# A change to a kernel

A Trainium2 kernel in raw Bass. Each change is traced through the code before it is run; then its result is given, and at the end why.

## The inputs

From the reference program:

~~~python
kernel_name = 'mk_gps_d2_gnn_r8_4cd7da'
~~~

The reference program's inputs, by name, type and shape:

~~~text
x: float32 [1024, 512]
src: int32 [33792]
dst: int32 [33792]
edge_attr_64: float32 [33792, 64]
L0_gnn_Wq: float32 [512, 512]
L0_gnn_bq: float32 [512]
L0_gnn_Wk: float32 [512, 512]
L0_gnn_bk: float32 [512]
L0_gnn_Wv: float32 [512, 512]
L0_gnn_bv: float32 [512]
L0_mix_w_qkv: float32 [512, 1536]
L0_mix_w_out: float32 [512, 512]
L0_mix_b_out: float32 [512]
L0_ffn_switch_w: float32 [16, 512]
L0_ffn_switch_b: float32 [16]
L0_ffn_expert_w: float32 [16, 512, 512]
L0_ffn_expert_b: float32 [16, 512]
L1_gnn_u: float32 [1, 16]
L1_gnn_W1: float32 [576, 1024]
L1_gnn_b1: float32 [1024]
L1_gnn_W2: float32 [1024, 512]
L1_gnn_b2: float32 [512]
L1_mix_base_centers: float32 [8, 16, 64]
L1_mix_center_deltas: float32 [8, 16, 64]
L1_mix_log_scales: float32 [8, 16]
L1_mix_log_amps: float32 [8, 16]
L1_mix_movement_scale_param: float32 [1]
L1_mix_temperature: float32 [1]
L1_mix_qkv_w: float32 [1536, 512]
L1_mix_out_w: float32 [512, 512]
L1_ffn_router_w: float32 [64, 512]
L1_ffn_w1: float32 [256, 512]
L1_ffn_b1: float32 [256]
L1_ffn_w2: float32 [512, 256]
L1_ffn_b2: float32 [512]
~~~

## The kernel

This version passes the check below. Parts that the changes do not touch are left out, as marked.

~~~python
from contextlib import ExitStack
import numpy as np
import concourse.bass as bass
from concourse import mybir
F32 = mybir.dt.float32
F32R = mybir.dt.float32r
I32 = mybir.dt.int32
BF16 = mybir.dt.bfloat16
U32 = mybir.dt.uint32
U16 = mybir.dt.uint16
ALU = mybir.AluOpType
ACT = mybir.ActivationFunctionType
AX = mybir.AxisListType.X
P = 128
N = 1024
D = 512
T = N // P
C = D // P
HALF = N // 2
TH = T // 2
EDGES = 33792
EK = 8
CHUNK = P * EK
NCH = EDGES // CHUNK
EA = 64
SCATTERS = EDGES // P
BATCH = 12
EXPERTS = 16
CAP = int(1.2 * N / EXPERTS)
SLOTS = EXPERTS * CAP
WRING = 6
E2 = 64
CAP2 = 512
HID = 1024
FFN = 256
HEADS = 8
PAIRS = HEADS // 2
HD = D // HEADS
SPLATS = 16
KROWS = 3 * SPLATS
MROWS = KROWS + 2
EPS = 1e-5
NEG = -1000000.0
BIG = 3.0e38
ATT_SCALE = float(1.0 / np.sqrt(np.float32(D)))
MIX_SCALE = 1.0 / float(np.sqrt(HD)) / N
K_ID, K_TRI, K_IOTA, K_ONE = 0, 128, 256, 384
K_TOK, K_REV16, K_REV64, K_LOQ, K_LOK, K_LO8, K_CUP, K_CDN, K_NHI = 512, 520, 536, 600, 601, 602, 610, 643, 676
K_COLS = 684
# ... lines 50 to 61 left out
    t[:, K_LO8:K_LO8 + T] = P * np.arange(T)[None, :]
    t[:, K_NHI:K_NHI + T] = -(P * np.arange(T)[None, :] + P - 1)
    t[:, K_CUP:K_CUP + NCH] = 1 + np.arange(NCH)[None, :]
    t[:, K_CDN:K_CDN + NCH] = NCH - np.arange(NCH)[None, :]
    return t
def plan_jobs():
    jobs = []
    turn = [0]
    def add(*name, bank=None):
        if bank is None:
            bank = turn[0] % 8
            turn[0] += 1
        jobs.append((name, bank))
    for t in range(T):
        add("xT", 0, t, bank=t % 4)
    for m in range(C):
        add("G", m, bank=4 + m)
    add("span", bank=0)
    add("spanT", bank=1)
    for m in range(C):
        add("GK", m)
    add("VK")
    for m in range(C):
        add("M", m)
    for m in range(C):
        add("B", m)
    add("U")
    add("R")
    for m in range(C):
        add("A", m)
    for th in range(2):
        for c in range(C):
            add("Q", c, th)
    for n in range(T + 1):
        if n < T:
            add("seg", n)
        if n > 0:
            add("segT", n - 1)
    for it in range(T):
        for jh in range(2):
            add("S", it, jh)
    for t in range(T):
        add("V", t)
    for t in range(T):
        add("PT", t, 0, bank=2 * (t % 2))
        add("PT", t, 1, bank=2 * (t % 2) + 1)
        add("AV", t, bank=4 + t % 2)
    turn[0] = 0
    for t in range(T):
        add("xT", 1, t)
    add("lT", 0, 0)
    add("lT", 0, 1)
    add("rt0")
    add("cum0")
    add("tot0")
    for e in range(EXPERTS + 1):
        if e < EXPERTS:
            add("eT", e, bank=4 + e % 2)
        if e > 0:
            add("eY", e - 1, bank=6 + (e - 1) % 2)
    turn[0] = 0
    add("aggT", 0)
    add("aggT", 1)
    for t in range(T):
        add("xT", 2, t)
    for hh in range(2):
        for th in range(2):
            for m in range(C):
                add("H", hh, th, m)
            for t in range(TH):
                add("HW", hh, th, t)
# ... lines 133 to 189 left out
WEIGHTS = [("mWk", 1, None), ("mWv", 3, None), ("mWo", 1, ("GK", 3)), ("mWqT", 3, ("VK",)),
# ... lines 191 to 194 left out
ROW_LOADS = [(0, 2), (2, 8), (8, 16)]
GROUPS = [((0, 2), (2, 4), (4, 6), (6, 8)), ((0, 4), (4, 7), (7, 8)), ((0, 4), (4, 8)), ((0, 4), (4, 7), (7, 8))]
def build(nc, a):
# ... lines 198 to 200 left out
    bank_of = dict(jobs)
# ... lines 202 to 213 left out
    with ExitStack() as ctx:
        def sb(name, shape, dt=F32):
            return ctx.enter_context(nc.sbuf_tensor(name, shape, dt))
        def f32(ap):
            return ap[:].bitcast(F32)
        def sem(name):
            return ctx.enter_context(nc.semaphore(name))
        xn = sb("xn", [P, T, D])
        arena = sb("arena", [P, max(NCH * EK * EA, 4 * T * D + 6 * P)])
        wraw = sb("wraw", [P, 2, C * D])
        slot = [sb(f"slot{i}", [P, 2, C, D], F32R) for i in range(4)]
        xT = [sb(f"xT{i}", [P, 2, C, HALF], F32R) for i in range(2)]
        kst = sb("kst", [P, K_COLS])
        dstf = sb("dstf", [P, NCH, EK])
        key = sb("key", [P, SCATTERS], U32)
        rowa = sb("rowa", [P, D])
        rowb = sb("rowb", [P, D])
        agg = sb("agg", [P, T, EA])
        cols = sb("cols", [P, 176])
        keyring = sb("keyring", [P, 2, BATCH], U32)
        zero16 = sb("zero16", [P, 1], U16)
        spans = sb("spans", [P, 2, NCH])
        plan = sb("plan", [1, 2, T], I32)
        idx = sb("idx", [P, 2, T], U32)
        bank = ctx.enter_context(nc.psum_tensor("bank", [P, 8, 512], F32))
        iota = kst[:, K_IOTA:K_IOTA + P]
        ident = kst[:, K_ID:K_ID + P]
        tri = kst[:, K_TRI:K_TRI + P]
        ones = kst[:, K_ONE:K_ONE + P]
        zero_row = kst[0:1, K_TRI:K_TRI + 1].bitcast(BF16)[:, 0:1].to_broadcast([1, P])
        one_row = kst[0:1, K_ONE:K_ONE + 2 * P].bitcast(BF16)
        edges = arena[:, 0:NCH * EK * EA].rearrange("p (c k d) -> p c k d", k=EK, d=EA)
        AW = T * D
        xres = arena[:, 0:AW].rearrange("p (t d) -> p t d", t=T)
        scores = arena[:, AW:3 * AW].rearrange("p (t j) -> p t j", t=T)
        nadj = arena[:, 3 * AW:4 * AW].bitcast(U16).rearrange("p (t j) -> p t j", t=T)
        ering = arena[:, AW:AW + WRING * C * D].rearrange("p (w c d) -> p w c d", w=WRING, c=C)
        gath = arena[:, AW:2 * AW].rearrange("p (t d) -> p t d", t=T)
        aggT = arena[0:EA + 1, 2 * AW:2 * AW + N]
        w1e = arena[0:EA + 1, 2 * AW + N:2 * AW + 2 * N]
        vone = arena[:, AW:AW + T * HEADS * (HD + 1)].rearrange("p (t h m) -> p t h m", t=T, h=HEADS)
        otmp = arena[0:HD + 1, 3 * AW - 2 * N:3 * AW].rearrange("p (r i) -> p r i", r=2)
        pring = arena[:, 3 * AW:4 * AW].rearrange("p (r i) -> p r i", r=4)
        tail = arena[:, 4 * AW:4 * AW + 6 * P].rearrange("p (r t e) -> p r t e", r=6, t=T)
        big6 = arena[:, AW:AW + 8 * D].rearrange("p (r t e) -> p r t e", r=8, t=T)
        onehot = xn[:, 0:2, :].rearrange("p k (t n) -> p k t n", n=P)
        ecopy = xn[:, 2:4, :][:, :, 0:4 * (EA + 1)].rearrange("p k (t d) -> p k t d", t=4)
        seg = xn[0:EA + 1, 4, 0:2 * P].rearrange("p (r n) -> p r n", r=2)
        qsq = xn[:, :, :].rearrange("p (r v a) d -> p r v (a d)", r=2, v=2)
        staging = [wraw[:, 0, :], wraw[:, 1, :]] + [xn[:, TH * i:TH * (i + 1), :].rearrange("p t d -> p (t d)") for i in range(2)]
        xb = [f32(slot[2 + e // 8])[0:CAP, e % 8 // C, e % C, :] for e in range(EXPERTS)]
        eb = [wraw[0:CAP, r % 2, r // 2 * D:(r // 2 + 1) * D] for r in range(4)]
        ey = [wraw[0:CAP, r, 2 * D:3 * D] for r in range(2)]
        xbT = [wraw[:, r, 3 * D:3 * D + C * CAP].rearrange("p (c s) -> p c s", c=C) for r in range(2)]
        srci = wraw[:, 1, 0:SCATTERS].bitcast(I32)
        dsti = wraw[:, 1, SCATTERS:2 * SCATTERS].bitcast(I32)
        dstc = wraw[:, 1, 2 * SCATTERS:3 * SCATTERS].bitcast(I32)
        cblk = agg[:, :, :].rearrange("p (c a) e -> p c (a e)", c=PAIRS)
        onesblk = kst[:, K_IOTA:K_IOTA + P]
        mneg = [agg[0:2 * T, 2 * v:2 * v + 2, :].rearrange("p a e -> p (a e)").bitcast(F32R) for v in range(2)]
        wdump = agg[:, :, :].rearrange("p t e -> p (t e)")
        ctr = dstf[:, :, :].rearrange("p c k -> p (c k)")[:, 0:3 * PAIRS * SPLATS].rearrange(
            "p (v c s) -> p v c s", v=3, c=PAIRS)
        stat = cols[:, 0:48].rearrange("p (t s) -> p t s", t=T)
        mv = cols[:, 48:64].rearrange("p (t s) -> p t s", t=T)
        rstd = cols[:, 64:72]
        c_a, c_b, c_c, c_d, c_e, c_f, c_g, c_h = (cols[:, 72 + 8 * i:80 + 8 * i] for i in range(8))
        ucol = cols[:, 136:140]
        bbcol = cols[:, 140:141]
        bqc, bkc = cols[:, 144:148], cols[:, 148:152]
        rcol = cols[:, 152:160]
        f1c = cols[:, 168:170]
        tmpc = cols[:, 170:172]
        sbrow = sb("sbrow", [P, EXPERTS])
        swT = sb("swT", [P, C, EXPERTS])
        swP = sb("swP", [P, 2, C, EXPERTS], F32R)
        rwP = slot[3][:, :, :, 0:E2]
        lT = [wraw[0:(EXPERTS, E2)[n], 1, 0:N] for n in range(2)]
        rwT = wraw[:, 0, 0:C * E2].rearrange("p (c e) -> p c e", c=C)
        par = dstf[:, :, :].rearrange("p c k -> p (c k)")[:, 192:192 + 10 * PAIRS].rearrange("p (r c) -> p r c", c=PAIRS)
        mx = key[:, 0:4 * T].bitcast(F32).rearrange("p (c b t) -> p c b t", c=2, b=2)
        def dram(name, shape, dt=F32):
            return nc.dram_tensor(name, shape, dt, kind="Internal").ap()
        adjd = dram("not_adjacent", (N * N, 1), U16)
        xbuf = dram("expert_rows", (SLOTS + N, D))
        ybuf = dram("expert_results", (SLOTS, D))
        mdram = dram("row_maxima", (PAIRS, 2, 2, N))
        mm_done = sem("mm_done")
        evicted = [sem(f"evicted{b}") for b in range(8)]
        hi_done = sem("hi_done")
        w_in = [sem(f"w_in{i}") for i in range(4)]
        w_hi = sem("w_hi")
        w_split = sem("w_split")
        x_in = [sem(f"x_in{i}") for i in range(4)]
        const_in = sem("const_in")
        ids_in = sem("ids_in")
        rows_in = sem("rows_in")
        small_in = sem("small_in")
        edges_in = [sem(f"edges_in{i}") for i in range(3)]
        fill_ready = sem("fill_ready")
        zero_ready = sem("zero_ready")
        ones_ready = sem("ones_ready")
        adj_cleared = sem("adj_cleared")
        buf_cleared = sem("buf_cleared")
        keys_ready = sem("keys_ready")
        dst_ready = sem("dst_ready")
        key_copied = sem("key_copied")
# ... lines 321 to 325 left out
        plan_ready = sem("plan_ready")
        onehots = sem("onehots")
        edges_copied = sem("edges_copied")
        halves = sem("half_chunks_summed")
# ... lines 330 to 335 left out
        chain = sem("vector_chain")
# ... lines 337 to 368 left out
        def finished(eng, *name):
            eng.wait_ge(mm_done, index[name] + 1)
        def emptied(eng, *name):
            eng.wait_ge(evicted[bank_of[name]], turn_of[name] + 1)
        def group_number(layer, g):
            return sum(len(x) for x in GROUPS[:layer]) + g
        def at(*name):
            return bank[:, bank_of[name], :]
        def hl(buf, *where):
            return (buf[(slice(None), 0, *where)], buf[(slice(None), 1, *where)])
        hi_order = {}
        def hi_number(name):
            return hi_order[name]
# ... lines 382 to 391 left out
        def turned(t):
            return hl(xT[t // TH], slice(None), slice(t % TH * P, t % TH * P + P))
        def bankcols(name, t=None):
            return at(*name).rearrange("p (c s) -> p c s", c=C)
# ... lines 396 to 419 left out
        def chunk_bounds(eng):
            return [(eng.value_load(plan[0:1, 0, n:n + 1], min_val=0, max_val=NCH - 1),
                     eng.value_load(plan[0:1, 1, n:n + 1], min_val=1, max_val=NCH)) for n in range(T)]
        blk = ctx.enter_context(nc.Block())
        @blk.sync
        def _(sp):
            sp.dma_start(kst[:, :], a["consts"]).then_inc(const_in, 16)
            xv = a["x"].rearrange("(t p) d -> p t d", p=P)
            for i in range(4):
                sp.dma_start(xn[:, 2 * i:2 * i + 2, :], xv[:, 2 * i:2 * i + 2, :]).then_inc(x_in[i], 16)
            for ap, name in ((srci, "src_scatter"), (dsti, "dst_scatter"), (dstc, "dst_chunks")):
                sp.dma_start(ap, a[name]).then_inc(ids_in, 16)
# ... lines 432 to 448 left out
            def load_weight(name):
                raw, arrived = staging[stage_of[name]], w_in[stage_of[name]]
                dst = raw.rearrange("p (c n) -> p c n", c=C)
                if last_staged[name] is not None:
                    sp.wait_ge(w_split, last_staged[name] + 1)
                if name == "F":
                    sp.dma_start(raw[:, 0:C * FFN].rearrange("p (c n) -> p c n", c=C),
                                 a["w1T"].rearrange("(c p) n -> p c n", p=P)).then_inc(arrived, 16)
                    sp.dma_start(raw[:, C * FFN:2 * C * FFN].rearrange("p (c n) -> p c n", c=2),
                                 a["w2T"].rearrange("(c p) n -> p c n", p=P)).then_inc(arrived, 16)
                else:
                    sp.dma_start(dst, wsrc[name]).then_inc(arrived, 16)
            load_weight("mWk")
            sp.wait_ge(fill_ready, 2)
            sp.dma_start(adjd.rearrange("(p a j) b -> p a (j b)", p=P, a=T),
                         agg[:, :, :].rearrange("p t e -> p (t e)").bitcast(U16).unsqueeze(1)
                         .to_broadcast([P, T, N])).then_inc(adj_cleared, 16)
            sp.wait_ge(dst_ready, 1)
            sp.wait_ge(keys_ready, 1)
# ... lines 468 to 470 left out
            def load_edges(i):
                w = slice(i * third, (i + 1) * third)
                sp.dma_start(edges[:, w].rearrange("p c k d -> p c (k d)"), ev[:, w]).then_inc(edges_in[i], 16)
# ... lines 474 to 479 left out
            sp.dma_start(sbrow[:, :], a["L0_ffn_switch_b"].rearrange("(a e) -> a e", a=1)
                         .to_broadcast([P, EXPERTS])).then_inc(small_in, 16)
            sp.dma_start(f1c, a["ffn_b1_col"]).then_inc(small_in, 16)
            load_weight("mWqT")
            load_edges(2)
            load_weight("WqT")
            load_weight("WkT")
            sp.dma_start(rowa[:, :], a["L0_gnn_bv"].rearrange("(a d) -> a d", a=1).to_broadcast([P, D])).then_inc(rows_in, 16)
            sp.dma_start(xbuf[0:SLOTS].rearrange("(p e) d -> p e d", p=CAP),
                         rowb[0:CAP, :].unsqueeze(1).to_broadcast([CAP, EXPERTS, D])).then_inc(buf_cleared, 16)
            sp.wait_ge(buf_cleared, 16)
            sp.dma_start(rowb[:, :], a["L0_mix_b_out"].rearrange("(a d) -> a d", a=1).to_broadcast([P, D])).then_inc(rows_in, 16)
            load_weight("Wv")
            for n in range(T):
                emptied(sp, "seg", n)
            sp.dma_start(xres, a["x"].rearrange("(t p) d -> p t d", p=P)).then_inc(xres_in, 16)
            for i in range(2):
                sp.wait_ge(scattered[i], 16 * SCATTERS // 2)
            sp.dma_start(nadj, adjd.rearrange("(t p j) b -> p t (j b)", p=P, t=T)).then_inc(adj_in, 16)
            def load_expert(e):
                if e >= WRING:
                    finished(sp, "eY", e - WRING)
                sp.dma_start(ering[:, e % WRING], a["ewT"][e].rearrange("(c p) f -> p c f", p=P)).then_inc(ew_in[e % WRING], 16)
            def load_rows(group):
                lo, hi = ROW_LOADS[group]
                rows = f32(slot[2 + lo // 8])[0:CAP, :, :, :].rearrange("p v c d -> p (v c) d")[:, lo % 8:lo % 8 + hi - lo, :]
                sp.dma_start(rows, xbuf[lo * CAP:hi * CAP].rearrange("(e p) d -> p e d", p=CAP)).then_inc(xb_in[group], 16)
            def load_bias(e):
                if e >= 4:
                    emptied(sp, "eY", e - 4)
                sp.dma_start(eb[e % 4], a["L0_ffn_expert_b"][e:e + 1].to_broadcast([CAP, D])).then_inc(eb_in[e % 4], 16)
            sp.wait_ge(p_ready, T)
            for t in range(T):
# ... lines 513 to 535 left out
            sp.dma_start(ctr[:, 0:2, :, :], a["splat_ctr"]).then_inc(par_in, 16)
            sp.dma_start(par[:, 8, 0:1], a["L1_mix_movement_scale_param"].rearrange("(a b) -> a b", a=1).to_broadcast([P, 1])).then_inc(par_in, 16)
            sp.dma_start(par[:, 8, 1:2], a["L1_mix_temperature"].rearrange("(a b) -> a b", a=1).to_broadcast([P, 1])).then_inc(par_in, 16)
            sp.wait_ge(bias_added, 1)
            sp.dma_start(rowa[:, :], a["L1_gnn_b2"].rearrange("(a d) -> a d", a=1).to_broadcast([P, D])).then_inc(rowa_in, 16)
            sp.dma_start(rowb[:, :], a["L1_ffn_b2"].rearrange("(a d) -> a d", a=1).to_broadcast([P, D])).then_inc(rowb_in, 16)
            sp.wait_ge(res_ready, 2 * T)
            sp.dma_start(w1e[0:EA], a["L1_gnn_W1"][D:D + EA]).then_inc(w1e_in, 16)
            sp.dma_start(w1e[EA:EA + 1], a["L1_gnn_b1"].rearrange("(a n) -> a n", a=1)).then_inc(w1e_in, 16)
            for name in ("W1b", "W2b", "Lq", "Lk", "Lv", "Lo"):
                load_weight(name)
# ... lines 547 to 568 left out
        def _(pool):
# ... lines 570 to 573 left out
            def scatter_half(i, h):
                pool.tensor_copy(keyring[:, h, :], key[:, bass.ds(i * (2 * BATCH) + h * BATCH, BATCH)]).then_inc(key_copied, 1)
                pool.wait_ge(key_copied, i * 2 + (h + 1))
                pool.sem_inc(batch_ready, 1)
                for b in range(BATCH):
                    pool.indirect_dma_start(adjd, bass.IndirectOffsetOnAxis(ap=keyring[:, h, b:b + 1], axis=0),
                                            zero16[:, :], None).then_inc(scattered[h], 16)
# ... lines 581 to 588 left out
            for t in range(T):
                pool.wait_ge(xn_ready, T + t + 1)
                pool.indirect_dma_start(xbuf, bass.IndirectOffsetOnAxis(ap=idx[:, 0, t:t + 1], axis=0),
                                        xn[:, t, :], None).then_inc(rows_sent, 16)
            pool.wait_ge(route_ready, 2)
            pool.wait_ge(y_out[0], 16 * EXPERTS // 2)
# ... lines 595 to 600 left out
            for t in range(T):
                pool.wait_ge(xn_ready, 2 * T + t + 1)
                pool.tensor_tensor(xres[:, t, :], xres[:, t, :], xn[:, t, :], ALU.add).then_inc(rows_added, 1)
            for t in range(T):
                pool.wait_ge(rows_added, t + 1)
                pool.tensor_tensor(xres[:, t, :], xres[:, t, :], rowa[:, :], ALU.add).then_inc(rows_added, 1)
        @blk.tensor
        def _(pe):
            def open_bank(*name):
                if turn_of[name]:
                    pe.wait_ge(evicted[bank_of[name]], turn_of[name])
                return at(*name)
            def close(ins):
                ins.then_inc(mm_done, 1)
            def mm3(out, L, R, start, stop, **kw):
                pe.matmul(out, L[1], R[0], start=start, stop=False, **kw)
                pe.matmul(out, L[0], R[0], start=False, stop=False, **kw)
                return pe.matmul(out, L[0], R[1], start=False, stop=stop, **kw)
            def turn_rows(layer, t):
                pe.wait_ge(xn_ready, layer * T + t + 1)
                o = open_bank("xT", layer, t)
                for c in range(C):
                    ins = pe.transpose(o[:, c * P:(c + 1) * P], xn[:, t, c * P:(c + 1) * P], ident)
                close(ins)
            def xt(t, c):
                return hl(xT[t // TH], c, slice(t % TH * P, t % TH * P + P))
            def sl(s, c, lo=0, hi=D):
                return hl(slot[s], c, slice(lo, hi))
            def product(name, L, R, ks=C, waits=None):
                o = open_bank(*name)
                for k in range(ks):
                    if waits:
                        waits(k)
                    ins = mm3(o, L(k), R(k), k == 0, k == ks - 1)
                close(ins)
            def chunk(c):
                return slice(c * P, (c + 1) * P)
            def router_logits(n, w):
                e = (EXPERTS, E2)[n]
                pe.wait_ge(router_split, n + 1)
                for th in range(2):
                    for t in range(th * TH, (th + 1) * TH):
                        emptied(pe, "xT", 2 * n + 1, t)
                    o = open_bank("lT", n, th)
                    for k in range(C):
                        ins = mm3(o[0:e, :], hl(w, k), hl(xT[th], k), k == 0, k == C - 1)
                    close(ins)
                name = "rt%d" % n
                o = open_bank(name)
                for t in range(T):
                    if t % TH == 0:
                        emptied(pe, "lT", n, t // TH)
                    ins = pe.transpose(o[:, t * e:(t + 1) * e], lT[n][:, chunk(t)], ident[0:e, 0:e])
                close(ins)
            pe.wait_ge(const_in, 16)
            for t in range(T):
                turn_rows(0, t)
                for m in range(C):
                    if t == 0:
                        open_bank("G", m)
                    ins = pe.matmul(at("G", m), xn[:, t, chunk(m)], xn[:, t, :], start=t == 0, stop=t == T - 1)
                    if t == T - 1:
                        close(ins)
            pe.wait_ge(span_done, 1)
            o = open_bank("span")
            close(pe.transpose(o[0:2 * NCH, 0:P], spans[:, :, :].rearrange("p a c -> p (a c)"), ident))
            emptied(pe, "span")
            o = open_bank("spanT")
            close(pe.transpose(o[0:1, 0:2 * NCH], cols[0:2 * NCH, 172:173], ident[0:2 * NCH, 0:2 * NCH]))
            for m in range(C):
                if m == 0:
# ... lines 672 to 675 left out
            pe.wait_ge(w_split, windex["mWv"] + 1)
            o = open_bank("VK")
            for p in range(C):
                for k in range(C):
# ... lines 680 to 693 left out
            pe.wait_ge(small_in, 80)
            o = open_bank("U")
            for m in range(C):
                for k in range(C):
                    for v in range(2):
                        pe.matmul(o[:, m:m + 1], f32(slot[2][:, v, k, chunk(m)]), bqc[:, k:k + 1],
                                  start=k == 0 and v == 0, stop=k == C - 1 and v == 1)
            for k in range(C):
                ins = pe.matmul(o[:, C:C + 1], bkc[:, k:k + 1].to_broadcast([P, P]), bqc[:, k:k + 1],
                                start=k == 0, stop=k == C - 1)
            close(ins)
            o = open_bank("R")
            for k in range(C):
                for v in range(2):
                    ins = pe.matmul(o, bkc[:, k:k + 1].to_broadcast([P, P]), f32(slot[0][:, v, k, :]),
                                    start=k == 0 and v == 0, stop=k == C - 1 and v == 1)
            close(ins)
            for m in range(C):
                product(("A", m), lambda k: sl(0, k, m * P, m * P + P), lambda k: sl(2, k))
            for m in range(C):
                emptied(pe, "A", m)
            for t in range(T):
                emptied(pe, "xT", 0, t)
            for th in range(2):
                for c in range(C):
                    product(("Q", c, th), lambda k: sl(3, k, c * P, c * P + P), lambda k: hl(xT[th], k))
            for i in range(3):
                pe.wait_ge(edges_in[i], 16)
            pe.wait_ge(plan_ready, 1)
            pe.wait_ge(ones_ready, 1)
            for k in range(2):
                pe.nop().then_inc(halves, 1)
            count = pe.alloc_register("pe_half_chunks")
            pe.reg_mov(count, 0)
            bounds = chunk_bounds(pe)
            for n in range(T + 1):
                if n < T:
                    o = open_bank("seg", n)[0:EA + 1, 0:P]
                    pe.matmul(o, zero_row[:, 0:EA + 1], one_row[:, 0:P], start=True, stop=False)
                    with pe.Fori(*bounds[n]) as c:
                        done = pe.snap(count, min_val=0, max_val=2 * T * NCH)
                        for k in range(2):
                            pe.wait_ge(onehots, done + (k + 1))
                            pe.wait_ge(edges_copied, done + (k + 1))
                            for j in range(4):
                                ins = pe.matmul(o, ecopy[:, k, j, :], onehot[:, k, j, :], start=False, stop=False)
                            ins.then_inc(halves, 1)
                        pe.reg_add(count, count, 2)
                    close(pe.matmul(o, zero_row[:, 0:EA + 1], one_row[:, 0:P], start=False, stop=True))
                if n > 0:
                    emptied(pe, "seg", n - 1)
                    o = open_bank("segT", n - 1)
                    close(pe.transpose(o[:, 0:EA + 1], seg[:, (n - 1) % 2, :], ident[0:EA + 1, 0:EA + 1]))
            for th in range(2):
                for c in range(C):
                    emptied(pe, "Q", c, th)
            for it in range(T):
                for jh in range(2):
                    product(("S", it, jh), lambda k: hl(slot[2 * (it // TH)], k, slice(it % TH * P, it % TH * P + P)),
                            lambda k: hl(xT[jh], k))
            pe.wait_ge(w_split, windex["Wv"] + 1)
            for t in range(T):
                product(("V", t), lambda k: xt(t, k), lambda k: sl(3, k))
            for t in range(T):
                emptied(pe, "V", t)
            for m in range(C):
                emptied(pe, "B", m)
            for t in range(T):
                pe.wait_ge(p_ready, t + 1)
                for g in range(2):
                    o = open_bank("PT", t, g)
                    for j in range(4):
                        jt = 4 * g + j
                        ins = pe.transpose(o[:, chunk(j)], scores[:, t, jt * P:(jt + 1) * P], ident)
                    close(ins)
                o = open_bank("AV", t)
                for k in range(C):
                    mm3(o, xt(t, k), sl(1, k), k == 0, False)
                for g in range(2):
                    emptied(pe, "PT", t, g)
                    for j in range(4):
                        jt = 4 * g + j
                        ins = mm3(o, hl(slot[3], 2 * (t % 2) + g, chunk(j)), sl(2 * (jt // TH), jt % TH),
                                  False, jt == T - 1)
                close(ins)
            for t in range(T):
# ... lines 780 to 782 left out
            oh0 = tail[:, 2, :, :].rearrange("p t e -> p (t e)")
            o = open_bank("cum0")
            close(pe.matmul(o[:, 0:P], tri, oh0, start=True, stop=True))
            o = open_bank("tot0")
            close(pe.matmul(o[:, 0:P], ones, oh0, start=True, stop=True))
            for e in range(EXPERTS + 1):
                if e < EXPERTS:
                    for group, (lo, _) in enumerate(ROW_LOADS):
                        if e == lo:
                            pe.wait_ge(xb_in[group], 16)
                    o = open_bank("eT", e)
                    for k in range(C):
                        ins = pe.transpose(o[:, k * CAP:(k + 1) * CAP], xb[e][:, chunk(k)], ident[0:CAP, 0:CAP])
                    close(ins)
                if e > 0:
                    m = e - 1
                    pe.wait_ge(ew_in[m % WRING], 16 * (m // WRING + 1))
                    emptied(pe, "eT", m)
                    o = open_bank("eY", m)
                    for k in range(C):
                        ins = pe.matmul(o[0:CAP, :], xbT[m % 2][:, k, :], ering[:, m % WRING, k, :], start=k == 0, stop=k == C - 1)
                    close(ins)
            for g in range(2):
                o = open_bank("aggT", g)
                for j in range(4):
                    ins = pe.transpose(o[0:EA, chunk(j)], agg[:, 4 * g + j, :], ident)
                close(ins)
            for t in range(T):
# ... lines 811 to 817 left out
            for hh in range(2):
                for th in range(2):
                    pe.wait_ge(w_split, windex[("W1a", "W1b")[hh]] + 1)
                    for m in range(C):
                        o = open_bank("H", hh, th, m)
                        for k in range(C):
                            mm3(o, sl(0, k, m * P, m * P + P), hl(xT[th], k), k == 0, False)
# ... lines 825 to 830 left out
            pe.wait_ge(blk_ready, 2)
            o = open_bank("csq")
            for c in range(PAIRS):
                ins = pe.matmul(o[:, c:c + 1], qsq[:, 0, 0, chunk(c)], ones[:, 0:1], start=True, stop=True)
            close(ins)
            for n, side in enumerate("qk"):
                pe.wait_ge(w_split, windex[("Lq", "Lk")[n]] + 1)
                for c in range(PAIRS + 1):
# ... lines 839 to 841 left out
                    if c > 0:
# ... lines 843 to 845 left out
                        for th in range(2):
                            o = open_bank("d2", side, c - 1, th)
                            w = slice(th * HALF, (th + 1) * HALF)
                            pe.matmul(o, onesblk, qsq[:, g % 2, 1, w], start=True, stop=False)
                            close(pe.matmul(o, cblk[:, c - 1, :], qsq[:, g % 2, 0, w], start=False, stop=True))
            def stack(s, c, rows, lo, hi):
                v = slot[s][:, :, :, :].rearrange("p a (b x) d -> p (a b) (x d)", x=2)
                return v[rows, c, lo:hi]
            def krows(h, n):
                return slice(64 * (h % 2), 64 * (h % 2) + n)
            def two(o, lhsT, s, c, rows):
                for jh in range(2):
                    ins = pe.matmul(bank[:, o + jh, :], lhsT, stack(s, c, rows, jh * HALF, (jh + 1) * HALF), start=True, stop=True)
                return ins
# ... lines 860 to 865 left out
            for step in attention_steps():
                if step[0] in ("L", "E", "oU", "oT") or (step[0] == "O" and step[2] == 0):
                    name = step if step[0] != "O" else ("O", step[1])
                    open_bank(*name)
                if step == ("E", 0, 0):
                    for t in range(T):
# ... lines 872 to 933 left out
        def send_y(act, e):
            emptied(act, "eY", e)
            act.dma_start(ybuf[e * CAP:(e + 1) * CAP], ey[e % 2]).then_inc(y_out[e % 2], 16)
        def vk_at(s, v, rows, cs):
            return s[rows, v, 0, :].rearrange("p (c e) -> p c e", c=C)[:, :, cs]
        @blk.scalar
        def _(act):
            steps = [0]
            def link(ins):
                steps[0] += 1
                ins.then_inc(achain, 1)
                act.wait_ge(achain, steps[0])
            def split_weight(name):
                i = windex[name]
                _, s, after = WEIGHTS[i]
                act.wait_ge(w_in[stage_of[name]], 16 * (place_of[name] + (2 if name == "F" else 1)))
                if after:
                    finished(act, *after)
                act.activation(slot[s][:, 0, :, :].rearrange("p c d -> p (c d)"), staging[stage_of[name]], ACT.Copy).then_inc(w_hi, 1)
            def hi(name, **kw):
                (h, _), src = target(name)
                finished(act, *name)
                act.activation(h, src, kw.pop("func", ACT.Copy), **kw).then_inc(hi_done, 1)
            def deviation(layer, g):
                w = slice(*GROUPS[layer][g])
                act.wait_ge(var_ready, group_number(layer, g) + 1)
                act.activation(rstd[:, w], rstd[:, w], ACT.Sqrt).then_inc(std_ready, 1)
# ... lines 961 to 1001 left out
            for n in range(T):
                with act.Fori(*bounds[n]) as c:
                    done = act.snap(count, min_val=0, max_val=2 * T * NCH)
                    for k in range(2):
                        act.wait_ge(halves, done + (k + 1))
                        part = edges[:, bass.ds(c, 1), 4 * k:4 * k + 4, :].rearrange("p c k d -> p (c k) d")
                        act.activation(ecopy[:, k, :, 0:EA], part, ACT.Copy).then_inc(edges_copied, 1)
                    act.reg_add(count, count, 2)
            for n in range(T):
# ... lines 1011 to 1016 left out
            def exponentials(t):
                act.wait_ge(masked, t + 1)
                act.activation(scores[:, t, :], scores[:, t, :], ACT.Exp, bias=c_a[:, t:t + 1],
                               accum_out=c_b[:, t:t + 1]).then_inc(exp_done, 1)
# ... lines 1021 to 1136 left out
            for f in range(2):
                for th in range(2):
                    name = ("F1", f, th)
                    finished(act, *name)
                    act.activation(xn[:, 2 * f + th, :], at(*name), ACT.Gelu, bias=f1c[:, f:f + 1]).then_inc(evicted[bank_of[name]], 1)
        @blk.vector
        def _(dve):
            steps = [0]
            def link(ins):
                steps[0] += 1
                ins.then_inc(chain, 1)
                dve.wait_ge(chain, steps[0])
            def split_weight(name):
                i = windex[name]
                s = WEIGHTS[i][1]
                dve.wait_ge(w_hi, i + 1)
                flat = slot[s][:, :, :, :].rearrange("p v c d -> p v (c d)")
                dve.tensor_tensor(flat[:, 1], staging[stage_of[name]], f32(flat[:, 0]), ALU.subtract).then_inc(w_split, 1)
            def lo(name, bias=None, op=ALU.add):
                (h, l), src = target(name)
                dve.wait_ge(hi_done, hi_number(name) + 1)
                if bias is None:
                    ins = dve.tensor_tensor(l, src, f32(h), ALU.subtract)
                else:
                    ins = dve.scalar_tensor_tensor(l, src, bias, f32(h), op, ALU.subtract)
                ins.then_inc(evicted[bank_of[name]], 1)
            def moments(t, src):
                link(dve.bn_stats(stat[:, t, :], src))
                return dve.bn_aggr(mv[:, t, :], stat[:, t, :])
            def variance(layer, g):
                w = slice(*GROUPS[layer][g])
                dve.tensor_scalar(rstd[:, w], mv[:, w, 1], EPS, None, ALU.add).then_inc(var_ready, 1)
            def normalise(layer, g, src):
                w = slice(*GROUPS[layer][g])
                dve.wait_ge(std_ready, group_number(layer, g) + 1)
                link(dve.reciprocal(rstd[:, w], rstd[:, w]))
                for t in range(*GROUPS[layer][g]):
                    dve.tensor_scalar(xn[:, t, :], src(t), mv[:, t, 0:1], rstd[:, t:t + 1], ALU.subtract, ALU.mult).then_inc(xn_ready, 1)
            dve.memset(agg[:, :, :].rearrange("p t e -> p (t e)").bitcast(U16), 1).then_inc(fill_ready, 1)
            dve.memset(rowb[:, :], 0.0).then_inc(fill_ready, 1)
            for t in range(T):
                dve.wait_ge(x_in[t // 2], 16)
                link(moments(t, xn[:, t, :]))
                if t % 2:
                    variance(0, t // 2)
                    if t > 2:
                        normalise(0, t // 2 - 1, lambda t: xn[:, t, :])
                    if t == 5:
                        dve.wait_ge(ids_in, 48)
                        dve.scalar_tensor_tensor(key[:, :], srci, float(N), dsti, ALU.mult, ALU.add).then_inc(keys_ready, 1)
                        dve.tensor_copy(dstf[:, :, :].rearrange("p c k -> p (c k)"), dstc).then_inc(dst_ready, 1)
                        dve.wait_ge(dst_ready, 1)
                        link(dve.tensor_reduce(spans[:, 0, :], dstf[:, :, :], AX, ALU.min))
                        link(dve.tensor_reduce(spans[:, 1, :], dstf[:, :, :], AX, ALU.max))
                        dve.tensor_scalar(spans[:, 0, :], spans[:, 0, :], -1.0, None, ALU.mult).then_inc(span_done, 1)
            normalise(0, 3, lambda t: xn[:, t, :])
            for t in range(T):
                lo(("xT", 0, t))
                if t in (1, 3):
                    split_weight(("mWk", "mWv")[t // 2])
            finished(dve, "span")
            dve.tensor_reduce(cols[0:2 * NCH, 172:173], at("span")[0:2 * NCH, 0:P], AX, ALU.max).then_inc(evicted[bank_of[("span",)]], 1)
            finished(dve, "spanT")
            scratch = slot[2][0:1, :, :, :].rearrange("p v c d -> p (v c d)")
# ... lines 1201 to 1207 left out
            def over_n(ap):
                return ap.unsqueeze(1).to_broadcast([1, T, NCH])
            def over_c(col):
                return kst[0:1, col:col + T].unsqueeze(2).to_broadcast([1, T, NCH])
            link(dve.tensor_tensor(near[0], over_n(f32(span[:, NCH:2 * NCH])), over_c(K_LO8), ALU.is_ge))
            link(dve.tensor_tensor(near[1], over_n(f32(span[:, 0:NCH])), over_c(K_NHI), ALU.is_ge))
# ... lines 1214 to 1217 left out
            link(dve.tensor_reduce(got[1], f32(near[1]), AX, ALU.max))
            link(dve.tensor_scalar(got[2], f32(got[1]), -1.0, float(NCH), ALU.mult, ALU.add))
            link(dve.tensor_scalar(got[2], f32(got[2]), float(NCH - 1), None, ALU.min))
            link(dve.tensor_scalar(got[3], f32(got[2]), 1.0, None, ALU.add))
            link(dve.tensor_tensor(got[3], f32(got[3]), f32(got[0]), ALU.max))
# ... lines 1223 to 1234 left out
                                               f32(vk_at(slot[0], 0, r, r)), ALU.mult, ALU.subtract)
            ins.then_inc(evicted[bank_of[("VK",)]], 1)
            split_weight("mWqT")
            for m in range(C):
                lo(("M", m))
            split_weight("WqT")
            for m in range(C):
                lo(("B", m))
            split_weight("WkT")
            finished(dve, "U")
            dve.tensor_copy(cols[:, 136:141], at("U")[:, 0:C + 1]).then_inc(evicted[bank_of[("U",)]], 1)
            emptied(dve, "U")
            finished(dve, "R")
            dve.wait_ge(adj_cleared, 16)
            for t in range(T):
                ins = dve.tensor_tensor_reduce(wdump, xn[:, t, :], at("R"), 1.0, 0.0, ALU.mult, ALU.add, rcol[:, t:t + 1])
                link(ins)
            dve.tensor_scalar(rcol, rcol, bbcol, ATT_SCALE, ALU.add, ALU.mult).then_inc(evicted[bank_of[("R",)]], 1)
            for m in range(C):
                lo(("A", m))
            for th in range(2):
                for c in range(C):
                    lo(("Q", c, th), bias=ucol[:, c:c + 1])
            split_weight("Wv")
            dve.wait_ge(router_hi, 1)
            dve.tensor_tensor(swP[:, 1], swT[:, :, :], f32(swP[:, 0]), ALU.subtract).then_inc(router_split, 1)
            def mean_features(n):
                finished(dve, "segT", n)
                o, c = at("segT", n), tmpc[:, n % 2:n % 2 + 1]
                link(dve.tensor_scalar(c, o[:, EA:EA + 1], 1.0, None, ALU.max))
                link(dve.reciprocal(c, c))
                dve.tensor_scalar(agg[:, n, :], o[:, 0:EA], c, None, ALU.mult).then_inc(evicted[bank_of[("segT", n)]], 1)
            dve.memset(ecopy[:, :, :, EA:EA + 1], 1.0).then_inc(ones_ready, 1)
            count = dve.alloc_register("dve_half_chunks")
            dve.reg_mov(count, 0)
            dve.wait_ge(plan_ready, 1)
            bounds = chunk_bounds(dve)
            for n in range(T):
                if n:
                    link(dve.tensor_scalar(dstf[:, :, :], dstf[:, :, :], float(-P), None, ALU.add))
                with dve.Fori(*bounds[n]) as c:
                    done = dve.snap(count, min_val=0, max_val=2 * T * NCH)
                    for k in range(2):
                        dve.wait_ge(halves, done + (k + 1))
                        ids = dstf[:, bass.ds(c, 1), 4 * k:4 * k + 4].rearrange("p c k -> p (c k)")
                        dve.tensor_tensor(onehot[:, k, :, :], ids.unsqueeze(2).to_broadcast([P, 4, P]),
                                          iota.unsqueeze(1).to_broadcast([P, 4, P]), ALU.is_equal).then_inc(onehots, 1)
                    dve.reg_add(count, count, 2)
                finished(dve, "seg", n)
                if n >= 2:
                    finished(dve, "segT", n - 2)
                dve.tensor_copy(seg[:, n % 2, :], at("seg", n)[0:EA + 1, 0:P]).then_inc(evicted[bank_of[("seg", n)]], 1)
                if n > 0:
                    mean_features(n - 1)
            mean_features(T - 1)
            dve.wait_ge(rows_in, 32)
            link(dve.tensor_tensor(rowa[:, :], rowa[:, :], rowb[:, :], ALU.add))
            dve.wait_ge(xres_in, 16)
            for t in range(T):
                ins = dve.tensor_tensor(xres[:, t, :], xres[:, t, :], rowa[:, :], ALU.add)
            ins.then_inc(bias_added, 1)
            link(dve.memset(tmpc[:, 0:1], NEG))
            def mask(t):
                for jh in range(2):
                    emptied(dve, "S", t, jh)
                link(dve.copy_predicated(scores[:, t, :], nadj[:, t, :], tmpc[:, 0:1].to_broadcast([P, N])))
                link(dve.tensor_reduce(c_c[:, t:t + 1], scores[:, t, :], AX, ALU.max))
                dve.tensor_scalar(c_a[:, t:t + 1], c_c[:, t:t + 1], -1.0, None, ALU.mult).then_inc(masked, 1)
            def scale(t):
                dve.wait_ge(exp_done, t + 1)
                link(dve.reciprocal(c_d[:, t:t + 1], c_b[:, t:t + 1]))
                dve.tensor_scalar(scores[:, t, :], scores[:, t, :], c_d[:, t:t + 1], None, ALU.mult).then_inc(p_ready, 1)
            for t in range(T):
                lo(("V", t))
                if t == 4:
                    dve.wait_ge(adj_in, 16)
                    mask(0)
                if t == 5:
                    mask(1)
                if t == 6:
                    scale(0)
            dve.wait_ge(bias_added, 1)
            for t in range(T + 1):
                if t < T:
                    for g in range(2):
                        lo(("PT", t, g))
                if t > 0:
                    s = t - 1
                    finished(dve, "AV", s)
                    dve.tensor_tensor(xres[:, s, :], at("AV", s), xres[:, s, :], ALU.add).then_inc(evicted[bank_of[("AV", s)]], 1)
                    emptied(dve, "AV", s)
                    link(moments(s, xres[:, s, :]))
                    if s in (3, 6, 7):
                        variance(1, (3, 6, 7).index(s))
                if t + 2 < T:
                    mask(t + 2)
                if t + 1 < T:
                    scale(t + 1)
            normalise(1, 0, lambda t: xres[:, t, :])
# ... lines 1334 to 1338 left out
            def before(Z, tot, cum, n):
                for t in range(1, T):
                    ins = dve.tensor_tensor(Z[:, t, :], tot[:, t - 1, :], Z[:, t - 1, :], ALU.add)
                    if t < T - 1:
                        link(ins)
                ins.then_inc(evicted[bank_of[("tot" + n,)]], 1)
                emptied(dve, "tot" + n)
                dve.tensor_tensor(Z, cum, Z, ALU.add).then_inc(evicted[bank_of[("cum" + n,)]], 1)
                emptied(dve, "cum" + n)
            L, X, OH, Y = tail[:, 0], tail[:, 1], tail[:, 2], tail[:, 3]
            def over_e(ap, e):
                return ap.unsqueeze(2).to_broadcast([P, T, e])
            def over_t(lo_, e):
                return kst[:, lo_:lo_ + e].unsqueeze(1).to_broadcast([P, T, e])
            dve.tensor_tensor(L, at("rt0")[:, 0:P].rearrange("p (t e) -> p t e", t=T),
                              sbrow[:, :].unsqueeze(1).to_broadcast([P, T, EXPERTS]), ALU.add).then_inc(evicted[bank_of[("rt0",)]], 1)
            emptied(dve, "rt0")
            link(dve.tensor_reduce(c_a, L, AX, ALU.max))
            dve.tensor_tensor(X, L, over_e(c_a, EXPERTS), ALU.subtract).then_inc(logit_ready, 1)
            link(dve.tensor_tensor(OH, L, over_e(c_a, EXPERTS), ALU.is_equal))
            link(dve.tensor_tensor(Y, OH, over_t(K_REV16, EXPERTS), ALU.mult))
            link(dve.tensor_reduce(c_b, Y, AX, ALU.max))
            dve.tensor_tensor(OH, Y, over_e(c_b, EXPERTS), ALU.is_equal).then_inc(onehot_ready, 1)
            dve.wait_ge(lexp_done, 1)
            link(dve.tensor_reduce(c_c, X, AX, ALU.add))
# ... lines 1364 to 1368 left out
            Z = tail[:, 4]
# ... lines 1370 to 1373 left out
            link(dve.tensor_reduce(c_d, Z, AX, ALU.add))
            link(dve.tensor_scalar(c_e, c_b, -float(CAP), float(SLOTS), ALU.mult, ALU.add))
            link(dve.tensor_scalar(c_f, c_d, float(CAP), None, ALU.is_lt))
            link(dve.tensor_scalar(c_g, c_d, float(CAP - 1), None, ALU.min))
            link(dve.tensor_tensor(c_g, c_g, c_e, ALU.add))
            link(dve.tensor_scalar(c_h, c_f, -1.0, 1.0, ALU.mult, ALU.add))
# ... lines 1380 to 1386 left out
            for t in range(T):
                dve.scalar_tensor_tensor(xres[:, t, :], xn[:, t, :], c_e[:, t:t + 1], xres[:, t, :], ALU.mult, ALU.add).then_inc(res_ready, 1)
            for e in range(EXPERTS):
                finished(dve, "eY", e)
# ... lines 1391 to 1396 left out
            for g in range(2):
                finished(dve, "aggT", g)
                dve.tensor_copy(aggT[0:EA, g * HALF:(g + 1) * HALF], at("aggT", g)[0:EA, :]).then_inc(evicted[bank_of[("aggT", g)]], 1)
            dve.memset(aggT[EA:EA + 1, :], 1.0).then_inc(blk_ready, 1)
            dve.wait_ge(res_ready, T)
            dve.wait_ge(rows_sent, 16 * T)
# ... lines 1403 to 1439 left out
            dve.wait_ge(xn_ready, 3 * T)
            dve.tensor_tensor(xn[:, 0, :], flat, flat, ALU.mult).then_inc(blk_ready, 1)
            for hh in range(2):
                for th in range(2):
# ... lines 1444 to 1542 left out
            def first_of(oh, logits, greatest):
                link(dve.tensor_tensor(oh, logits, over_e(greatest, E2), ALU.is_equal))
                link(dve.tensor_tensor(Y, oh, over_t(K_REV64, E2), ALU.mult))
                link(dve.tensor_reduce(c_b, Y, AX, ALU.max))
                link(dve.tensor_tensor(oh, Y, over_e(c_b, E2), ALU.is_equal))
# ... lines 1548 to 1581 left out
SHAPES = [("x", (N, D), F32), ("src_scatter", (P, SCATTERS), I32), ("dst_scatter", (P, SCATTERS), I32),
# ... lines 1583 to 1593 left out
def kernel(**inputs):
# ... lines 1595 to 1597 left out
    def turn(name):
        return np.swapaxes(given[name], -1, -2)
# ... lines 1600 to 1628 left out
    for name, shape, dt in SHAPES:
        arrays["in_" + name] = np.ascontiguousarray(laid[name])
        aps[name] = nc.dram_tensor("in_" + name, shape, dt, kind="ExternalInput").ap()
    aps["out"] = nc.dram_tensor("out_x", (N, D), F32, kind="ExternalOutput").ap()
# ... lines 1633 to 1636 left out
~~~

## The check

Each version is built for the chip and then run in the instruction-level simulator with its race detector on. The run must end, and the outputs must be finite and agree with the reference within bounds. A version can fail by a data race, a semaphore race, a deadlock, NaN or inf, wrong values, a read of memory that it has not written, or a refusal by the build. The simulator fills memory that was never written with NaN and refuses most reads of bytes that still belong to an earlier tile.

## Change 1, to the kernel above

~~~diff
--- before.py
+++ after.py
@@ -92,11 +92,11 @@
     for th in range(2):
         for c in range(C):
             add("Q", c, th)
-    for n in range(T + 1):
+    for n in range(T + 2):
         if n < T:
             add("seg", n)
-        if n > 0:
-            add("segT", n - 1)
+        if n > 1:
+            add("segT", n - 2)
     for it in range(T):
         for jh in range(2):
             add("S", it, jh)
@@ -258,7 +258,7 @@
         big6 = arena[:, AW:AW + 8 * D].rearrange("p (r t e) -> p r t e", r=8, t=T)
         onehot = xn[:, 0:2, :].rearrange("p k (t n) -> p k t n", n=P)
         ecopy = xn[:, 2:4, :][:, :, 0:4 * (EA + 1)].rearrange("p k (t d) -> p k t d", t=4)
-        seg = xn[0:EA + 1, 4, 0:2 * P].rearrange("p (r n) -> p r n", r=2)
+        seg = xn[0:EA + 1, 4, 0:3 * P].rearrange("p (r n) -> p r n", r=3)
         qsq = xn[:, :, :].rearrange("p (r v a) d -> p r v (a d)", r=2, v=2)
         staging = [wraw[:, 0, :], wraw[:, 1, :]] + [xn[:, TH * i:TH * (i + 1), :].rearrange("p t d -> p (t d)") for i in range(2)]
         xb = [f32(slot[2 + e // 8])[0:CAP, e % 8 // C, e % C, :] for e in range(EXPERTS)]
@@ -726,7 +726,7 @@
             count = pe.alloc_register("pe_half_chunks")
             pe.reg_mov(count, 0)
             bounds = chunk_bounds(pe)
-            for n in range(T + 1):
+            for n in range(T + 2):
                 if n < T:
                     o = open_bank("seg", n)[0:EA + 1, 0:P]
                     pe.matmul(o, zero_row[:, 0:EA + 1], one_row[:, 0:P], start=True, stop=False)
@@ -740,10 +740,10 @@
                             ins.then_inc(halves, 1)
                         pe.reg_add(count, count, 2)
                     close(pe.matmul(o, zero_row[:, 0:EA + 1], one_row[:, 0:P], start=False, stop=True))
-                if n > 0:
-                    emptied(pe, "seg", n - 1)
-                    o = open_bank("segT", n - 1)
-                    close(pe.transpose(o[:, 0:EA + 1], seg[:, (n - 1) % 2, :], ident[0:EA + 1, 0:EA + 1]))
+                if n > 1:
+                    emptied(pe, "seg", n - 2)
+                    o = open_bank("segT", n - 2)
+                    close(pe.transpose(o[:, 0:EA + 1], seg[:, (n - 2) % 3, :], ident[0:EA + 1, 0:EA + 1]))
             for th in range(2):
                 for c in range(C):
                     emptied(pe, "Q", c, th)
@@ -1265,6 +1265,11 @@
                 link(dve.reciprocal(c, c))
                 dve.tensor_scalar(agg[:, n, :], o[:, 0:EA], c, None, ALU.mult).then_inc(evicted[bank_of[("segT", n)]], 1)
             dve.memset(ecopy[:, :, :, EA:EA + 1], 1.0).then_inc(ones_ready, 1)
+            def copy_sums(n):
+                finished(dve, "seg", n)
+                if n >= 3:
+                    finished(dve, "segT", n - 3)
+                dve.tensor_copy(seg[:, n % 3, :], at("seg", n)[0:EA + 1, 0:P]).then_inc(evicted[bank_of[("seg", n)]], 1)
             count = dve.alloc_register("dve_half_chunks")
             dve.reg_mov(count, 0)
             dve.wait_ge(plan_ready, 1)
@@ -1280,13 +1285,13 @@
                         dve.tensor_tensor(onehot[:, k, :, :], ids.unsqueeze(2).to_broadcast([P, 4, P]),
                                           iota.unsqueeze(1).to_broadcast([P, 4, P]), ALU.is_equal).then_inc(onehots, 1)
                     dve.reg_add(count, count, 2)
-                finished(dve, "seg", n)
-                if n >= 2:
-                    finished(dve, "segT", n - 2)
-                dve.tensor_copy(seg[:, n % 2, :], at("seg", n)[0:EA + 1, 0:P]).then_inc(evicted[bank_of[("seg", n)]], 1)
-                if n > 0:
-                    mean_features(n - 1)
-            mean_features(T - 1)
+                if n >= 3:
+                    mean_features(n - 3)
+                if n >= 1:
+                    copy_sums(n - 1)
+            copy_sums(T - 1)
+            for n in range(T - 3, T):
+                mean_features(n)
             dve.wait_ge(rows_in, 32)
             link(dve.tensor_tensor(rowa[:, :], rowa[:, :], rowb[:, :], ALU.add))
             dve.wait_ge(xres_in, 16)
~~~

### Trace

**1. Diff, hunk by hunk.**
- `plan_jobs`: the loop runs to `T + 2` and lists `segT` two trips after its `seg`. This touches banks and the `mm_done` index.
- `seg` view: three slots of 128 columns in row 4 of `xn`, where there were two.
- PE loop: `T + 2` trips, transposing `seg[:, (n - 2) % 3, :]` as job `segT n-2`.
- DVE: new `copy_sums(n)`, which waits on `seg n` and `segT n-3` and writes slot `n % 3`.
- DVE trip: one-hots of n, then `mean_features(n - 3)`, then `copy_sums(n - 1)`. After the loop come `copy_sums(7)` and means 5, 6, 7.

**2. Does PE issue jobs in list order?** The list gives seg0, seg1, seg2, segT0, seg3, segT1, seg4, segT2, seg5, segT3, seg6, segT4, seg7, segT5, segT6, segT7. PE trip 2 does seg2 then segT0, trip 7 does seg7 then segT5, and trips 8 and 9 do segT6 and segT7. The orders match, so each `index[name] + 1` on `mm_done` names the right closing instruction. There are still 16 jobs.

**3. Banks.** The printed turns before `seg` are GK 4, VK 1, M 4, B 4, U 1, R 1, A 4, Q 8: 27 in all, so seg0 is in bank 3. The banks then are:
- seg0 3, seg1 4, seg2 5, segT0 6, seg3 7, segT1 0, seg4 1, segT2 2;
- seg5 3, segT3 4, seg6 5, segT4 6, seg7 7, segT5 0, segT6 1, segT7 2.

S starts at bank 3, as before. The second tenants wait in `open_bank` for seg0, seg1, seg2, segT0, seg3, segT1, seg4 and segT2 respectively. All those evictions are DVE instructions, and on each bank they come in tenancy order (bank 4: copy 1 in trip 2, mean 3 in trip 6). The count on `evicted[b]` therefore identifies its event. While DVE reads a finished bank, PE cannot reopen it.

**4. First trips, looking for a cycle.** DVE trip 0 makes the one-hots of 0. Trip 1 makes those of 1, then copy 0 waits for seg0. Trip 2 makes 2, then copy 1. Trip 3 makes 3, then mean 0 waits for segT0. PE reaches segT0 after seg2 and needs `emptied(pe, "seg", 0)`, given in trip 1. Copy 2 then waits for seg2, already closed before segT0.

**5. Middle and last trips.** Before the one-hots of 5, DVE has waited for segT1 and seg3 (trip 4). Both precede seg4 on PE, and segT1 needs copy 1 from trip 2. Trip 7 waits for segT4, after seg6, whose bank 5 needs copy 2. It then waits for seg6 and segT3. At the end, copy 7 waits for seg7 and segT4, both reached with the one-hots of 7 issued. Mean 5 needs segT5, which needs copy 5 (trip 6) and bank 0 free by mean 1. segT6 needs copy 6 and mean 7 needs copy 7, both issued earlier. No wait points forward.

**6. The third slot.** `3 * P` is 384 of the row's 512 columns, so the view stays inside row 4. Writing slot 0 for seg3 waits for segT0, slot 1 for seg7 waits for segT4, and slot 2 for seg5 waits for segT2. PE reads each slot after `emptied`, using the same modulus with `n - 2`.
Could older accesses still use columns 256:384? The layer-0 transposes and G products closed before job R, for which DVE waited. DVE's own R reductions over `xn` are linked. Any weight staged in `staging[3]` would cover the whole row, old slots included. The Wv split is issued before this loop; its staging index is in left-out lines. Later row-4 writes by `normalise(1, ...)` follow mean 7, hence every transpose.

**7. One-hot and edge rings.** DVE may now begin trip n+1 before seg n closes. Can it overwrite a one-hot half still being read? The line `dve.wait_ge(halves, done + (k + 1))` holds each half until PE's previous use of it. The counter carries on across trips, and ACT's copies use the same count without any seg wait.

**8. The wait that left the trip's end.** `finished(dve, "seg", n)` formerly stood between the last one-hot of trip n and `link(dve.tensor_scalar(dstf[:, :, :], dstf[:, :, :], float(-P), ...))` of trip n+1. It proved that the one-hots had completed. Now trip 0 runs into that in-place subtraction with no wait, and trip 1 has only `copy_sums(0)` between. Is this a write after an unfinished read of `dstf`?
Both instructions are on VectorE. The Trainium skill's PSUM page says the VectorE queue is strict FIFO. Its VectorE page reports stale results for same-engine reads after writes, and warns that an op which is not held may start before the previous pipeline drains. The danger described there is an output not yet visible. Here the earlier op only reads `dstf`, and writes `onehot`. The later op must stream its own `dstf` input through the same read side and the pipeline before it writes, so a reversal is not suggested. The reverse dependence, subtraction to next one-hot, is closed by `link`. The Trainium skill does not say how a race detector classes such a same-engine write after read, so this remains the one real doubt.

**9. `tmpc`.** Means 5 and 7 share column 1 and now run close together. Between them mean 6 performs two linked instructions issued after mean 5's final read, and mean 7 starts only after the second. The later `memset(tmpc[:, 0:1], NEG)` comes after mean 7's links, as before.

**10. Other consumers.** SP still waits for every `seg` eviction before loading `xres` over the edges. By then all edge copies have been consumed by closed products. The means write each `agg` row once, before the bias addition. Operand shapes and memories match the removed instructions: PSUM to SBUF copies of 65 by 128 fp32. ACT lines 1011 to 1016 are left out and are not judged.

**11. Weighing.** Job order, banks, slots and counters agree on every trip, and no cycle appears. The riskiest new access is the `dstf` subtraction, ordered after the last one-hot only by the in-order Vector queue. Slot reuse is closed by `finished(dve, "segT", n - 3)`. The forecast is a pass, with a reported data race on `dstf` as the main alternative.

Verdict before the run: it passes the check (chance of passing: 66 in 100).

### Result

The version failed with a data race.

~~~text
RaceCondition: Single-core race (core 0)
WRITE(dstf) without proper synchronization with prior op READ(dstf) which is DVE instruction #130, but this WRITE is only synchronized with DVE instructions through #129.
Prior Instruction I-6067 : DVE TensorTensor out=[dt.float32@xn_set:[[4096, 128], [1, 512]]] in=[dt.float32@dstf_set:R[DVE_tmp_6072][[264, 128], [1, 4], [0, 128]], dt.float32@kst_set+256:[[684, 128], [0, 4], [1, 128]]] op=AluOpType.is_equal  update:S[onehots]++1
Current Instruction I-6087 : DVE TensorScalarPtr out=[dt.float32@dstf_set:[[264, 128], [1, 264]]] in=[dt.float32@dstf_set:[[264, 128], [1, 264]], -128] op0=AluOpType.add reverse0=False op1=AluOpType.bypass reverse1=False apply_transpose=False is_tensor_scalar_addr=False is_scalar_tensor_tensor=False is_tensor_tensor_scan=False negate_second_output=False  update:S[vector_chain]++1
~~~

## Trying a fix

Step 8 named this pair. Prior instruction #130 is a one-hot reading `dstf` (I-6067); the current WRITE is the in-place subtraction (I-6087), synchronized only through #129. Removing `finished(dve, "seg", n)` exposed it. The repair needs a completion wait on `onehots`, which does not wait for PE.

~~~diff
--- before.py
+++ after.py
@@ -1285,4 +1285,5 @@
                         dve.tensor_tensor(onehot[:, k, :, :], ids.unsqueeze(2).to_broadcast([P, 4, P]),
                                           iota.unsqueeze(1).to_broadcast([P, 4, P]), ALU.is_equal).then_inc(onehots, 1)
+                    dve.wait_ge(onehots, done + 2)
                     dve.reg_add(count, count, 2)
                 if n >= 3:
~~~

Each loop pass now ends only when both of its one-hots have completed, so the next subtraction of `dstf` follows every read. The target `done + 2` counts exactly the increments DVE has already issued; later ones come after the wait, and PE need not act, so no cycle forms. The remaining risk is a second race in the delayed copies or means, though their links, slots and bank turns agree. Chance of passing: 88 in 100.

The patched version passed the check.

The pass confirms that a wait on `onehots` removes the reported race; the patched version was not run on a chip. The patch orders more than needed: it waits in every chunk pass, where one wait before each shift would do. "needs a completion wait on `onehots`" is too narrow: a wait on `halves` would also prove the read, but would hold DVE for PE.

## Why change 1 failed

The message shows for this pair that VectorE's queue order does not count; a wait or an explicit drain must cover the earlier read. Before the change, PE closed `seg n` only after waiting for every `onehots` count of trip n, and DVE waited for that close before the next shift. The change moves that wait past the shift.

On a chip the harm is unclear. The PSUM page calls VectorE strict FIFO, while the VectorE page measures stale reads after writes, not this reverse order. Not run.

The trace in hindsight. Step 8 went wrong. It found the exact pair and the departed wait, then closed it with "a reversal is not suggested" and, in step 11, "ordered after the last one-hot only by the in-order Vector queue". That took in-order issue as enough for a checker that wants a semaphore. The code showed the contrary practice: the kernel puts `link` or another wait between dependent Vector instructions. The one-hot increments only `onehots`, and no DVE wait reached through PE covered it before the shift.

The step also named only the ends of trips 0 and 1, and missed that of trip 2. The message's "through #129" suggests that a wait on a later DVE instruction covers earlier ones. On that reading, `mean_features(n - 3)` with its linked instructions covers the one-hots from trip 3 on, leaving the shifts of trips 1, 2 and 3 exposed. The patched version passed with the job order, banks and slot waits of steps 2 to 6 unchanged.

To carry over. When a wait is moved later or removed, list the same-engine reads and writes it proved complete, and find what still orders each one before the next access that conflicts with it. For a Vector write after a Vector read that must be a semaphore wait, direct or through a later instruction, or an explicit drain; VectorE's queue order alone does not satisfy this race detector.
